# A change to a kernel

A Trainium2 kernel in raw Bass. Each change is traced through the code before it is run; then its result is given, and at the end why.

## The kernel

This version passes the check below. Parts that the changes do not touch are left out, as marked.

~~~python
from contextlib import ExitStack
import concourse.bass as bass
from concourse import mybir
from concourse.alu_op_type import AluOpType as ALU
ACT = mybir.ActivationFunctionType
F32 = mybir.dt.float32
F16 = mybir.dt.float16
I32 = mybir.dt.int32
AX = mybir.AxisListType
P = 128
BANK = 512
IMAGES, CH, SIDE, PATCH = 32, 3, 96, 16
GRID = SIDE // PATCH
EMB = 256
KE = EMB // P
TOK = GRID * GRID + 2
FEAT = CH * PATCH * PATCH
KF = FEAT // P
HALF = PATCH // 2
GI = 3
GT = GI * TOK
NG = -(-IMAGES // GI)
LAST_ROWS = (IMAGES - GI * (NG - 1)) * TOK
XIMG = 16
XROWS = XIMG * GRID
# ... lines 26 to 33 stand in the diff
NCH = NG // CG
LN_EPS = 1e-5
RSQRT_MAGIC = float(0x5F3759DF)
NEWTON_TURNS = 3
NEWTON_OPS = 3 * NEWTON_TURNS + 1
QUANT = 1.0 / 127.0
XSCALE = 2.0 ** 11
HSCALE = 2.0 ** -3
class Group:
    def __init__(self, i, c):
        self.n = 2 * i + c
        self.buf = c % 2
        self.turn = i + c // 2
        self.real = not isinstance(self.n, int) or 0 <= self.n < NG
def positive(n):
    return not isinstance(n, int) or n > 0
def vit_kernel(nc, x, cls_tok, w_emb, b_emb, cls_token, pos_emb, qkv_w, qkv_b, o_w, o_b,
               qn_w, qn_b, kn_w, kn_b, w_gate, w_up, w_down, out):
    with ExitStack() as ctx:
        def sb(name, shape, dt=F32):
            return ctx.enter_context(nc.sbuf_tensor(name, shape, dt))
        def sem(name):
            return ctx.enter_context(nc.semaphore(name))
        ident = sb("ident", [P, P])
        ident16 = sb("ident16", [P, P], F16)
        xrow = sb("xrow", [P, XTILES, CH, PATCH, GRID, PATCH])
        xcut = sb("xcut", [P, CH, 2, GRID, HALF * PATCH])
        xpt = sb("xpt", [P, KF, NG * GI, TOK])
        xs = sb("xs", [P, 2, KF, GT])
        wemb = sb("wemb", [P, CH, 2, EMB])
        wqkv_raw = sb("wqkv_raw", [P, QKV // P, EMB])
        wqkv = sb("wqkv", [P, KE, QKV])
        wo_raw = sb("wo_raw", [P, KE, EMB])
        wo = sb("wo", [P, KE, EMB])
        wmean = sb("wmean", [P, KE, 2 * HEADS])
        bqkv = sb("bqkv", [P, QKV])
        bmean = sb("bmean", [P, 2 * HEADS])
        bo = sb("bo", [P, EMB])
# ... lines 72 to 80 stand in the diff
        mv1 = sb("mv1", [P, 2, 2])
        ve1 = sb("ve1", [P, 2])
        rstd1 = sb("rstd1", [P, 2])
        xn1 = sb("xn1", [P, 2, EMB])
        x1t = sb("x1t", [P, 2, KE, GT])
        qk = sb("qk", [P, 2, 2 * EMB])
        sq = sb("sq", [P, 2 * EMB])
        ss = sb("ss", [P, 2, 2 * HEADS])
        ve_qk = sb("ve_qk", [P, 2 * HEADS])
        rstd_qk = sb("rstd_qk", [P, 2, 2 * HEADS])
        newton = sb("newton", [P, 2 * HEADS])
# ... lines 92 to 103 stand in the diff
        stats2 = sb("stats2", [P, 6])
        mv2 = sb("mv2", [P, 2])
        ve2 = sb("ve2", [P, 1])
        rstd2 = sb("rstd2", [P, 1])
        xn2 = sb("xn2", [P, EMB])
        x2hi = sb("x2hi", [P, KE, NG * GT], F16)
        x2lo = sb("x2lo", [P, KE, NG * GT], F16)
        wraw = xrow.rearrange("p t c a w b -> p t (c a w b)")[:, 0].bitcast(I32).rearrange("p (n e) -> p n e", n=3)
        w16 = sb("w16", [P, 3, MT * EMB], F16)
        wgt = sb("wgt", [P, KE, HID], F16)
        wut = sb("wut", [P, KE, HID], F16)
        wdt = sb("wdt", [P, MT, EMB], F16)
        sil = sb("sil", [P, 2, CG * GT])
# ... lines 117 to 125 stand in the diff
        rows_loaded, cols_loaded = sem("rows_loaded"), sem("cols_loaded")
        ident_zero, ident_ready, ident16_ready = sem("ident_zero"), sem("ident_ready"), sem("ident16_ready")
        rows_zeroed, xpt_zeroed, qm_zeroed = sem("rows_zeroed"), sem("xpt_zeroed"), sem("qm_zeroed")
        consts_ready, par_ready, tok_added, qkv_w_centred = sem("consts_ready"), sem("par_ready"), sem("tok_added"), sem("qkv_w_centred")
        means_done, bmeans_done, kln_ready = sem("means_done"), sem("bmeans_done"), sem("kln_ready")
        xcut_ready = sem("xcut_ready")
        xt_done, xt_evac_act, xt_evac_dve = sem("xt_done"), sem("xt_evac_act"), sem("xt_evac_dve")
        wt_done, wt_evac = sem("wt_done"), sem("wt_evac")
# ... lines 134 to 143 left out
        ve_qk_done, rstd_qk_done, qkn_done, qkt_evac = sem("ve_qk_done"), sem("rstd_qk_done"), sem("qkn_done"), sem("qkt_evac")
        max_done, sub_done, exp_done, sum_done = sem("max_done"), sem("sub_done"), sem("exp_done"), sem("sum_done")
        rsum_done, probs_ready, pt_evac, ot_evac = sem("rsum_done"), sem("probs_ready"), sem("pt_evac"), sem("ot_evac")
# ... lines 147 to 149 left out
        w16_ready, fwt_done, fwt_evac = sem("w16_ready"), sem("fwt_done"), sem("fwt_evac")
        gu_done, silu_done, hf_done = sem("gu_done"), sem("silu_done"), sem("hf_done")
        hhi_done, hlo_done, down_done = sem("hhi_done"), sem("hlo_done"), sem("down_done")
        y_ready, y_stored = sem("y_ready"), sem("y_stored")
# ... lines 154 to 172 stand in the diff
            x_dram = x.rearrange("b c (hp p1) w -> b hp c (p1 w)", p1=PATCH)
            xrow_flat = xrow.rearrange("p t c a w b -> p t c (a w b)")
            def load_x(t):
                for c in range(CH):
                    sp.dma_start(xrow_flat[0:XROWS, t, c], x_dram[t * XIMG:(t + 1) * XIMG, :, c]).then_inc(x_loaded[t], 16)
            load_x(0)
            sp.dma_start(wqkv_raw[:], qkv_w.rearrange("(t p) k -> p t k", p=P)).then_inc(wqkv_loaded, 16)
            sp.dma_start(wo_raw[:], o_w.rearrange("(t p) k -> p t k", p=P)).then_inc(wo_loaded, 16)
            w_dram = w_emb.rearrange("(h p c) e -> p h (c e)", h=2, p=P)
            for hh in range(2):
                sp.dma_start(wemb[:, :, hh, :], w_dram[:, hh].rearrange("p (c e) -> p c e", c=CH)).then_inc(wemb_loaded, 16)
            for n, v in enumerate((qn_w, qn_b, kn_w, kn_b)):
                sp.dma_start(lnp[:, n:n + 1], v.partition_broadcast(P // HD).rearrange("r (d a) -> r d a", a=1)).then_inc(cols_loaded, 16)
            load_x(1)
            sp.wait_ge(xcut_ready, KF)
            for n, w in enumerate((w_gate, w_up)):
                sp.dma_start(wraw[:, n].rearrange("p (t k) -> p t k", t=MT), w.rearrange("(t p) k -> p t k", p=P)).then_inc(ffn_loaded[n], 16)
            sp.dma_start(wraw[:, 2].rearrange("p (t k) -> p t k", t=KE), w_down.rearrange("(t p) k -> p t k", p=P)).then_inc(ffn_loaded[2], 16)
            def move_v(g):
# ... lines 192 to 194 left out
                sp.wait_ge(v_ready, count)
                sp.wait_ge(v2_free, count)
                for im in range(GI):
                    for hp in range(2):
# ... lines 199 to 205 stand in the diff
                sp.dma_start(out_rows[g * GT:g * GT + rows], h2[0:rows, g]).then_inc(y_stored, 16)
            sp.wait_ge(y_stored, 16 * NG)
        @block.gpsimd
        def _(pool):
            nc.gpsimd.memset(ident[:], 0.0).then_inc(ident_zero, 1)
            pool.wait_ge(ident_zero, 1)
            nc.gpsimd.affine_select(out=ident[:], in_=ident[:], compare_op=ALU.not_equal, fill=1.0, base=0,
                                    pattern=[[-1, P]], channel_multiplier=1).then_inc(ident_ready, 1)
            nc.gpsimd.memset(tok_pos[:], 0.0).then_inc(rows_zeroed, 1)
            nc.gpsimd.memset(xpt.rearrange("p k b t -> p k b t")[:, :, IMAGES:NG * GI, :], 0.0)
            nc.gpsimd.memset(xpt[:, :, 0:IMAGES, 0:2], 0.0).then_inc(xpt_zeroed, 1)
            nc.gpsimd.memset(mhalf[:], -0.5).then_inc(consts_ready, 1)
            nc.gpsimd.memset(qm[:], 0.0).then_inc(qm_zeroed, 1)
# ... lines 219 to 250 left out
            def norm_qk(g):
                if not g.real:
                    return
                pool.wait_ge(rstd_qk_done, g.n + 1)
                view = qk[0:GT, g.buf].rearrange("p (h d) -> p h d", d=HD)
                nc.gpsimd.tensor_tensor(view, view, rstd_qk[0:GT, g.buf].unsqueeze(2).to_broadcast([GT, 2 * HEADS, HD]),
                                        ALU.mult).then_inc(qkn_done, 1)
            def norm_probs(g):
# ... lines 259 to 261 left out
                view = prob[0:GT, g.buf].rearrange("p j h k -> p (j h) k")
                nc.gpsimd.tensor_tensor(view, view, rsum[0:GT, g.buf].unsqueeze(2).to_broadcast([GT, HEADS, TOK]),
                                        ALU.mult).then_inc(probs_ready, 1)
            pool.wait_ge(rows_loaded, 16 * (4 * GI + 2))
# ... lines 266 to 306 stand in the diff
            def embed(g):
                if not g.real:
# ... lines 309 to 315 stand in the diff
            def turn_xn1(g):
                if not g.real:
                    return
                pe.wait_ge(xn1_done, g.n + 1)
                for k in range(KE):
                    mm = pe.transpose(emb_ps[:, k * GT:(k + 1) * GT], xn1[0:GT, g.buf, k * P:(k + 1) * P], ident[0:GT, 0:GT])
                mm.then_inc(x1t_done, 1)
            def project_qkv(g):
# ... lines 324 to 326 left out
                if positive(g.n - 2):
                    pe.wait_ge(pt_evac, 2 * (g.n - 2))
                for k in range(KE):
                    pe.matmul(ptq_ps0[0:GT], x1t[:, g.buf, k], wqkv[:, k, 0:2 * EMB], start=(k == 0), stop=(k == KE - 1))
                for k in range(KE):
                    mm = pe.matmul(ptq_ps1[0:GT, 0:EMB], x1t[:, g.buf, k], wqkv[:, k, 2 * EMB:QKV], start=(k == 0), stop=(k == KE - 1))
                mm.then_inc(qkv_done, 1)
            def turn_qk(g):
# ... lines 335 to 337 left out
                if g.real and (not isinstance(g.n, int) or g.n + 1 < NG):
                    pe.wait_ge(x1t_evac, g.n + 2)
                for k in range(2 * KE):
                    mm = pe.transpose(emb_ps[:, k * GT:(k + 1) * GT], qk[0:GT, g.buf, k * P:(k + 1) * P], ident[0:GT, 0:GT])
                mm.then_inc(qkt_done, 1)
# ... lines 343 to 356 stand in the diff
                mm.then_inc(scores_done, 1)
            def turn_probs(g):
                if not g.real:
                    return
                pe.wait_ge(probs_ready, g.n + 1)
# ... lines 362 to 372 stand in the diff
                    return
                pe.wait_ge(pt_evac, 2 * (g.n + 1))
                pe.wait_ge(v_moved[g.buf], 16 * 2 * GI * (g.turn + 1))
                if positive(g.n):
# ... lines 377 to 386 stand in the diff
                    return
                pe.wait_ge(ot_evac, g.n + 1)
                for k in range(KE):
                    mm = pe.matmul(out_ps[0:GT, 0:EMB], ot[:, k], wo[:, k], start=(k == 0), stop=(k == KE - 1))
                mm.then_inc(o_done, 1)
            def turn_xn2(g):
# ... lines 393 to 395 left out
                for k in range(KE):
                    mm = pe.transpose(out_ps[:, k * GT:(k + 1) * GT], xn2[0:GT, k * P:(k + 1) * P], ident[0:GT, 0:GT])
                mm.then_inc(x2t_done, 1)
            def slot(i, s):
                embed(Group(i, s + 2))
                turn_probs(Group(i, s - 1))
                turn_xn2(Group(i, s - 2))
                scores(Group(i, s))
                turn_xn1(Group(i, s + 2))
                attend(Group(i, s - 1))
# ... lines 406 to 426 stand in the diff
            acc = (ptq_ps0, ptq_ps1, out_ps)
            def gate_up(c, m, groups):
                T = groups * GT
# ... lines 430 to 440 stand in the diff
            def down(c, m, groups):
                pe.wait_ge(hhi_done, c * MT + m + 1)
                pe.wait_ge(hlo_done, c * MT + m + 1)
                if m == 0 and positive(c):
                    pe.wait_ge(y_ready, c * CG)
                for q in range(groups):
                    for part in (hhi, hlo):
                        mm = pe.matmul(acc[q][0:GT, 0:EMB], part[:, m % 2, q * GT:(q + 1) * GT], wdt[:, m],
                                       start=(m == 0 and part is hhi), stop=(m == MT - 1 and part is hlo))
                mm.then_inc(down_done, 1)
            def chunk(c, groups):
                for m in range(MT):
# ... lines 453 to 455 left out
                down(c, MT - 1, groups)
            chunk(0, CG)
            with pe.Fori(1, NCH) as c:
                chunk(c, CG)
# ... lines 460 to 485 stand in the diff
            def load_xs(g):
                if not g.real:
                    return
                if positive(g.n - 1):
                    act.wait_ge(emb_done, g.n - 1)
                act.dma_start(xs[:, g.buf], xpt.rearrange("p k b t -> p k (b t)")[:, :, bass.ds(g.n * GT, GT)]).then_inc(xs_loaded[g.buf], 16)
            def evac_pt(g):
                if not g.real:
                    return
                if positive(g.n):
                    act.wait_ge(v2_free, g.n + 2)
                for b in range(2):
                    act.wait_ge(pt_done, 2 * g.n + b + 1)
                    nc.scalar.copy(pt[:, b * HG:(b + 1) * HG], (ptq_ps0, ptq_ps1)[b][0:PAIR, 0:HG * GT].rearrange("p (c t) -> p c t", c=HG)).then_inc(pt_evac, 1)
            def exponentials(g):
                if not g.real:
                    return
                act.wait_ge(sub_done, g.n + 1)
                view = prob[0:GT, g.buf].rearrange("p j h k -> p (j h k)")
                nc.scalar.activation(view, view, ACT.Exp, scale=float(HD) ** -0.5).then_inc(exp_done, 1)
            def evac_ot(g):
# ... lines 507 to 511 left out
                nc.scalar.copy(ot[:], out_ps[:, 0:KE * GT].rearrange("p (k t) -> p k t", k=KE)).then_inc(ot_evac, 1)
            def evac_x1t(g):
# ... lines 514 to 516 left out
                nc.scalar.copy(x1t[:, g.buf], emb_ps[:, 0:KE * GT].rearrange("p (k t) -> p k t", k=KE)).then_inc(x1t_evac, 1)
            def evac_qkt(g):
                if not g.real:
# ... lines 520 to 532 stand in the diff
                if not g.real:
                    return
                act.wait_ge(qk_ready, g.n + 1)
                if positive(g.n):
                    act.wait_ge(ss_done, g.n)
                nc.scalar.activation(sq[0:GT], qk[0:GT, g.buf], ACT.Square).then_inc(sq_done, 1)
            def high_x2(g):
# ... lines 540 to 542 left out
                nc.scalar.copy(x2hi[:, :, bass.ds(g.n * GT, GT)], out_ps[:, 0:KE * GT].rearrange("p (k t) -> p k t", k=KE)).then_inc(x2hi_done, 1)
            def slot(i, s):
                evac_pt(Group(i, s - 1))
                high_x2(Group(i, s - 2))
                evac_x1t(Group(i, s + 2))
                exponentials(Group(i, s))
                evac_ot(Group(i, s - 1))
# ... lines 550 to 572 stand in the diff
                    n = c * MT + m
                    act.wait_ge(gu_done, n + 1)
                    if positive(n - 1):
                        act.wait_ge(hf_done, n - 1)
                    nc.scalar.activation(sil[:, m % 2, 0:T], score_ps[:, m % 2, 0:T], ACT.Silu, scale=QUANT / XSCALE).then_inc(silu_done, 1)
# ... lines 578 to 580 left out
                    nc.scalar.copy(hhi[:, m % 2, 0:T], hf[:, m % 2, 0:T]).then_inc(hhi_done, 1)
            chunk(0, CG)
            with act.Fori(1, NCH) as c:
                chunk(c, CG)
            chunk(NCH, NG - NCH * CG)
        @block.vector
# ... lines 587 to 622 stand in the diff
            nc.vector.tensor_tensor(tok_add[0:GT], tok_add[0:GT], tok_pos[0:GT], ALU.add).then_inc(tok_added, 1)
            dve.wait_ge(bmeans_done, 1)
            nc.vector.tensor_scalar(bmean[0:GT], bmean[0:GT], 1.0 / HD, None, ALU.mult).then_inc(bmeans_done, 1)
# ... lines 626 to 650 stand in the diff
                    return
                dve.wait_ge(emb_done, g.n + 1)
                if positive(g.n - 1):
                    dve.wait_ge(res_ready, g.n - 1)
                nc.vector.tensor_tensor(h_emb[0:GT, g.buf], emb_ps[0:GT, 0:EMB], tok_add[0:GT], ALU.add).then_inc(h_ready, 1)
                dve.wait_ge(h_ready, g.n + 1)
                nc.vector.bn_stats(stats1[0:GT, g.buf], h_emb[0:GT, g.buf]).then_inc(stats1_done, 1)
            def token_variance(g):
                if not g.real:
                    return
                nc.vector.bn_aggr(mv1[0:GT, g.buf], stats1[0:GT, g.buf]).then_inc(mv1_done, 1)
                dve.wait_ge(mv1_done, g.n + 1)
                nc.vector.tensor_scalar(ve1[0:GT, g.buf:g.buf + 1], mv1[0:GT, g.buf, 1:2], LN_EPS, None, ALU.add).then_inc(ve1_done, 1)
            def sum_probs(g):
                if not g.real:
# ... lines 666 to 674 stand in the diff
                    return
                dve.wait_ge(rstd1_done, g.n + 1)
                if positive(g.n - 1):
                    dve.wait_ge(x1t_done, g.n - 1)
                nc.vector.tensor_scalar(xn1[0:GT, g.buf], h_emb[0:GT, g.buf], mv1[0:GT, g.buf, 0:1], rstd1[0:GT, g.buf:g.buf + 1],
                                        ALU.subtract, ALU.mult).then_inc(xn1_done, 1)
# ... lines 681 to 696 left out
            def norm_residual(g):
# ... lines 698 to 700 left out
                nc.vector.tensor_scalar(xn2[0:GT], hcur[0:GT], mv2[0:GT, 0:1], rstd2[0:GT], ALU.subtract, ALU.mult).then_inc(xn2_done, 1)
            def bias_qkv(g):
# ... lines 703 to 706 left out
                    dve.wait_ge(qkt_done, g.n - 1)
                nc.vector.tensor_tensor(qk[0:GT, g.buf], ptq_ps0[0:GT], bqkv[0:GT, 0:2 * EMB], ALU.add).then_inc(qk_ready, 1)
                if positive(g.turn):
# ... lines 710 to 720 stand in the diff
                if not g.real:
                    return
                y, half, v = rstd_qk[0:GT, g.buf], newton[0:GT], ve_qk[0:GT]
                base = g.n * NEWTON_OPS
                dve.wait_ge(ve_qk_done, g.n + 1)
                if positive(g.n - 1):
                    dve.wait_ge(qkn_done, g.n - 1)
                nc.vector.tensor_scalar(half.bitcast(I32), v.bitcast(I32), 1, None, ALU.arith_shift_right).then_inc(newton_done, 1)
                dve.wait_ge(newton_done, base + 1)
                nc.vector.tensor_scalar(y.bitcast(I32), half.bitcast(I32), -1.0, RSQRT_MAGIC, ALU.mult, ALU.add).then_inc(newton_done, 1)
                for t in range(NEWTON_TURNS):
                    dve.wait_ge(newton_done, base + 3 * t + 2)
                    nc.vector.scalar_tensor_tensor(out=half, in0=y, scalar=-0.5, in1=y, op0=ALU.mult, op1=ALU.mult).then_inc(newton_done, 1)
                    dve.wait_ge(newton_done, base + 3 * t + 3)
                    nc.vector.tensor_tensor(half, half, v, ALU.mult).then_inc(newton_done, 1)
                    dve.wait_ge(newton_done, base + 3 * t + 4)
                    nc.vector.scalar_tensor_tensor(out=y, in0=half, scalar=1.5, in1=y, op0=ALU.add, op1=ALU.mult)\
                        .then_inc(newton_done if t < NEWTON_TURNS - 1 else rstd_qk_done, 1)
            def low_x2(g):
# ... lines 740 to 742 left out
                nc.vector.tensor_tensor(x2lo[:, :, bass.ds(g.n * GT, GT)], out_ps[:, 0:KE * GT].rearrange("p (k t) -> p k t", k=KE),
                                        x2hi[:, :, bass.ds(g.n * GT, GT)], ALU.subtract).then_inc(x2lo_done, 1)
            def slot(i, s):
                embedded, attended = Group(i, s + 2), Group(i, s - 1)
                embed_tokens(embedded)
                if embedded.real:
# ... lines 749 to 769 stand in the diff
                T = groups * GT
                for m in range(MT):
                    n = c * MT + m
# ... lines 773 to 779 stand in the diff
                dve.wait_ge(down_done, (c + 1) * MT)
                for q in range(groups):
                    row = h2[0:GT, c * CG + q]
                    nc.vector.scalar_tensor_tensor(out=row, in0=acc[q][0:GT, 0:EMB], scalar=QUANT / HSCALE,
                                                   in1=row, op0=ALU.mult, op1=ALU.add).then_inc(y_ready, 1)
            chunk(0, CG)
            with dve.Fori(1, NCH) as c:
                chunk(c, CG)
            chunk(NCH, NG - NCH * CG)
# ... lines 789 to 805 left out
~~~

## The check

Each version is built for the chip and then run in the instruction-level simulator with its race detector on. The run must end, and the outputs must be finite and agree with the reference within bounds. A version can fail by a data race, a semaphore race, a deadlock, NaN or inf, wrong values, a read of memory that it has not written, or a refusal by the build. The simulator fills memory that was never written with NaN and refuses most reads of bytes that still belong to an earlier tile. The race detector takes semaphore waits and drains, with what follows from them, as order. Queue order serves between TensorE's matmuls and transposes, except in the row-tile case below; on another engine it does not order a compute instruction's write after an earlier compute instruction's read, whatever the distance. It also counts as data races, when nothing orders them, two engines on one PSUM bank and 32-partition quadrant, reads included; two matmuls from different row tiles of one tiling mode into one bank and quadrant; and two Pool instructions in which different Q7 cores both read or both write the same 16 partitions, the cores being counted from each operand's start partition. A wait on an engine's compute instruction covers its earlier compute instructions. Most reads of SBUF or PSUM bytes last written under another tensor's name are refused, padding included.

## Change 1, to the kernel above

~~~diff
--- before.py
+++ after.py
@@ -26,8 +26,10 @@
 XTILES = IMAGES // XIMG
 HEADS, HD = 16, 16
 QKV = 3 * EMB
-HG = 4
+HG = 2
+HR = P // HG // HD
 PAIR = 2 * TOK
+NPAIR = HEADS // 2
 HID = 768
 MT = HID // P
 CG = 3
@@ -72,9 +74,9 @@
         tok_pos = sb("tok_pos", [P, EMB])
         tok_add = sb("tok_add", [P, EMB])
         lnp = sb("lnp", [P, 4])
-        par = sb("par", [P, 2])
-        klnw = sb("klnw", [P, 2])
-        klnb = sb("klnb", [P, 2])
+        par = sb("par", [P, HR])
+        klnw = sb("klnw", [P, HR])
+        klnb = sb("klnb", [P, HR])
         mhalf = sb("mhalf", [P, 1])
         h_emb = sb("h_emb", [P, 2, EMB])
         stats1 = sb("stats1", [P, 2, 6])
@@ -92,12 +94,12 @@
         vt = sb("vt", [P, 2, 2, HD, HEADS // 2])
         v2 = sb("v2", [PAIR, 2, GI, 2 * HD, HEADS // 2])
         qm = sb("qm", [P, KE, GI * (GT + TOK)])
-        k2 = sb("k2", [P, KE, 2, GT])
-        prob = sb("prob", [P, 2, HG, 2 * 2, TOK])
+        k2 = sb("k2", [P, KE, HR, GT])
+        prob = sb("prob", [P, 2, HG, KE * HR, TOK])
         smax = sb("smax", [P, 2, HEADS])
         ssum = sb("ssum", [P, 2, HEADS])
         rsum = sb("rsum", [P, 2, HEADS])
-        pt = sb("pt", [PAIR, HG * 2, GT])
+        pt = sb("pt", [PAIR, NPAIR, GT])
         ot = sb("ot", [P, KE, GT])
         h2 = sb("h2", [P, NG, EMB])
         hcur = sb("hcur", [P, EMB])
@@ -117,9 +119,12 @@
         hf = sb("hf", [P, 2, CG * GT])
         hhi = sb("hhi", [P, 2, CG * GT], F16)
         hlo = sb("hlo", [P, 2, CG * GT], F16)
-        ps = [ctx.enter_context(nc.psum_tensor(f"ps{b}", [P, BANK], F32)) for b in range(4, 8)]
+        def bank(name):
+            return ctx.enter_context(nc.psum_tensor(name, [P, BANK], F32))
         score_ps = ctx.enter_context(nc.psum_tensor("score_ps", [P, HG, BANK], F32))
-        ptq_ps0, ptq_ps1, out_ps, emb_ps = ps
+        spare_ps = ctx.enter_context(nc.psum_tensor("spare_ps", [P, 2, BANK], F32))
+        ptq_ps0, ptq_ps1, out_ps, emb_ps = bank("ptq_ps0"), bank("ptq_ps1"), bank("out_ps"), bank("emb_ps")
+        x_banks = [score_ps[:, 0], score_ps[:, 1], spare_ps[:, 0], spare_ps[:, 1]]
         x_loaded = [sem(f"x_loaded{t}") for t in range(XTILES)]
         wemb_loaded, wqkv_loaded, wo_loaded = sem("wemb_loaded"), sem("wqkv_loaded"), sem("wo_loaded")
         ffn_loaded = [sem(f"ffn_loaded{i}") for i in range(3)]
@@ -154,19 +159,29 @@
         out_rows = out.rearrange("b t e -> (b t) e")
         FW_SETS = MT * KE
         FW_BATCH = 4
+        QKT_EVACS = 1 + HR
         XT_WP = 3
         XT_BATCHES = KF * (GRID // XT_WP)
         W_BATCHES = (QKV // P) * KE // 4 + KE * KE // 4
         AHEAD, BEHIND = 2, 2
         steady = (NG - AHEAD - BEHIND) // 2
-        def slots(eng, run_slot):
+        def x_bank(n):
+            return x_banks[n % 4] if n < XT_BATCHES else x_banks[2 + n % 2]
+        def slots(eng, run_slot, before_slot):
             for s in range(-AHEAD, BEHIND):
+                before_slot.get(s, lambda: None)()
                 run_slot(0, s)
             with eng.Fori(0, steady) as i:
                 run_slot(i, BEHIND)
                 run_slot(i, BEHIND + 1)
             for s in range(BEHIND + 2 * steady, NG + BEHIND):
                 run_slot(0, s)
+        def x_turned(n):
+            return x_bank(n)[:, 0:XT_WP * XROWS].rearrange("p (wp b hp) -> p wp b hp", wp=XT_WP, b=XIMG)
+        def x_patches(n):
+            t, f, w0 = n // XT_BATCHES, n % XT_BATCHES // (GRID // XT_WP), n % (GRID // XT_WP) * XT_WP
+            tokens = xpt[:, f, t * XIMG:(t + 1) * XIMG, 2:TOK]
+            return tokens.rearrange("p b (hp wp) -> p wp b hp", wp=GRID)[:, w0:w0 + XT_WP]
         block = ctx.enter_context(nc.Block())
         @block.sync
         def _(sp):
@@ -199,7 +214,7 @@
                         sp.dma_start(v2[hp * TOK:(hp + 1) * TOK, g.buf, im, hp * HD:(hp + 1) * HD], vt[im * TOK:(im + 1) * TOK, g.buf, hp]).then_inc(v_moved[g.buf], 16)
             def slot(i, s):
                 move_v(Group(i, s + 1))
-            slots(sp, slot)
+            slots(sp, slot, {})
             for g in range(NG):
                 sp.wait_ge(y_ready, g + 1)
                 rows = GT if g < NG - 1 else LAST_ROWS
@@ -266,41 +281,44 @@
             def slot(i, s):
                 rstd_of_tokens(Group(i, s + 2))
                 residual(Group(i, s + 2))
+                norm_qk(Group(i, s + 1))
                 norm_probs(Group(i, s))
                 rstd_of_residual(Group(i, s - 1))
-                norm_qk(Group(i, s + 2))
                 keep_residual(Group(i, s - 1))
-            slots(pool, slot)
+            def cast_ffn_weights():
+                for w in range(3):
+                    pool.wait_ge(ffn_loaded[w], 16)
+                    nc.gpsimd.tensor_copy(w16[:, w], wraw[:, w]).then_inc(w16_ready, 1)
+            slots(pool, slot, {1: cast_ffn_weights})
         @block.tensor
         def _(pe):
             pe.wait_ge(ident_ready, 1)
-            n = 0
-            for t in range(XTILES):
+            def turn_x(t):
+                n = t * XT_BATCHES
                 for f in range(KF):
                     pe.wait_ge(xcut_ready, t * KF + f + 1)
                     for w0 in range(0, GRID, XT_WP):
-                        bank = score_ps[:, n % HG]
-                        if n >= HG:
-                            pe.wait_ge(xt_evac_act if n % 2 == 0 else xt_evac_dve, (n - HG) // 2 + 1)
+                        used = n - 4 if t == 0 else n - 2
+                        if used >= 0:
+                            pe.wait_ge(xt_evac_dve if used % 2 else xt_evac_act, used // 2 + 1)
                         for w in range(XT_WP):
-                            src = xcut[0:XROWS, f // 2, f % 2, w0 + w]
-                            mm = pe.transpose(bank[:, w * XROWS:(w + 1) * XROWS], src, ident[0:XROWS, 0:XROWS])
+                            mm = pe.transpose(x_bank(n)[:, w * XROWS:(w + 1) * XROWS], xcut[0:XROWS, f // 2, f % 2, w0 + w],
+                                              ident[0:XROWS, 0:XROWS])
                         mm.then_inc(xt_done, 1)
                         n += 1
-                if t == 0:
-                    pe.wait_ge(wqkv_loaded, 16)
-                    pe.wait_ge(wo_loaded, 16)
-                    m = 0
-                    for raw, tiles in ((wqkv_raw, QKV // P), (wo_raw, KE)):
-                        for k in range(KE):
-                            for r0 in range(0, tiles, 3 if tiles > KE else 2):
-                                step = 3 if tiles > KE else 2
-                                if m >= 2:
-                                    pe.wait_ge(wt_evac, m - 1)
-                                for r in range(step):
-                                    mm = pe.transpose(ps[m % 2][:, r * P:(r + 1) * P], raw[:, r0 + r, k * P:(k + 1) * P], ident[:])
-                                mm.then_inc(wt_done, 1)
-                                m += 1
+            turn_x(0)
+            pe.wait_ge(wqkv_loaded, 16)
+            pe.wait_ge(wo_loaded, 16)
+            m = 0
+            for raw, tiles, step in ((wqkv_raw, QKV // P, 3), (wo_raw, KE, KE)):
+                for k in range(KE):
+                    for r0 in range(0, tiles, step):
+                        if m >= 2:
+                            pe.wait_ge(wt_evac, m - 1)
+                        for r in range(step):
+                            mm = pe.transpose((ptq_ps0, ptq_ps1)[m % 2][:, r * P:(r + 1) * P], raw[:, r0 + r, k * P:(k + 1) * P], ident[:])
+                        mm.then_inc(wt_done, 1)
+                        m += 1
             pe.wait_ge(wemb_loaded, 32)
             pe.wait_ge(qkv_w_centred, 3)
             pe.wait_ge(wt_evac, 6)
@@ -309,7 +327,7 @@
                     return
                 pe.wait_ge(xs_loaded[g.buf], 16 * (g.turn + 1))
                 if positive(g.n - 1):
-                    pe.wait_ge(qkt_evac, 3 * (g.n - 1))
+                    pe.wait_ge(qkt_evac, QKT_EVACS * (g.n - 1))
                 for f in range(KF):
                     mm = pe.matmul(emb_ps[0:GT, 0:EMB], xs[:, g.buf, f], wemb[:, f // 2, f % 2], start=(f == 0), stop=(f == KF - 1))
                 mm.then_inc(emb_done, 1)
@@ -343,14 +361,14 @@
             def scores(g):
                 if not g.real:
                     return
-                pe.wait_ge(qkt_evac, 3 * (g.n + 1))
+                pe.wait_ge(qkt_evac, QKT_EVACS * (g.n + 1))
                 if positive(g.n):
                     pe.wait_ge(sub_done, g.n)
                 for a in range(KE):
                     for im in range(GI):
                         for j in range(HG):
-                            rows = slice(j * 32, (j + 1) * 32)
-                            mm = pe.matmul(score_ps[0:GT, j, a * PAIR:(a + 1) * PAIR],
+                            rows = slice(j * (P // HG), (j + 1) * (P // HG))
+                            mm = pe.matmul(score_ps[0:GT, j, a * HR * TOK:(a + 1) * HR * TOK],
                                            qm[rows, a, im * GT:(im + 1) * GT],
                                            k2[rows, a, :, im * TOK:(im + 1) * TOK],
                                            start=(im == 0), stop=(im == GI - 1))
@@ -362,11 +380,10 @@
                 if not isinstance(g.n, int) or g.n + 2 < NG:
                     pe.wait_ge(qk_ready, g.n + 3)
                     pe.wait_ge(v_ready, g.n + 3)
-                for c in range(2 * HG):
-                    bank = ptq_ps0 if c < HG else ptq_ps1
+                for c in range(NPAIR):
                     src = prob[0:GT, g.buf].rearrange("p j h k -> p (j h k)")[:, c * PAIR:(c + 1) * PAIR]
-                    mm = pe.transpose(bank[0:PAIR, (c % HG) * GT:(c % HG + 1) * GT], src, ident[0:GT, 0:GT])
-                    if c % HG == HG - 1:
+                    mm = pe.transpose((ptq_ps0, ptq_ps1)[c // 4][0:PAIR, (c % 4) * GT:(c % 4 + 1) * GT], src, ident[0:GT, 0:GT])
+                    if c % 4 == 3:
                         mm.then_inc(pt_done, 1)
             def attend(g):
                 if not g.real:
@@ -377,10 +394,11 @@
                     pe.wait_ge(x2lo_done, g.n)
                 for a in range(KE):
                     for im in range(GI):
-                        for j in range(HG):
-                            mm = pe.matmul(out_ps[j * 32:(j + 1) * 32, a * GT + im * TOK:a * GT + (im + 1) * TOK],
-                                           v2[:, g.buf, im, :, a * HG + j],
-                                           pt[:, 2 * j + a, im * TOK:(im + 1) * TOK], start=True, stop=True)
+                        for c in range(NPAIR // KE):
+                            at = (c // 2) * (2 * KE) + a * 2 + c % 2
+                            mm = pe.matmul(out_ps[c * 32:(c + 1) * 32, a * GT + im * TOK:a * GT + (im + 1) * TOK],
+                                           v2[:, g.buf, im, :, a * (NPAIR // KE) + c],
+                                           pt[:, at, im * TOK:(im + 1) * TOK], start=True, stop=True)
                 mm.then_inc(v2_free, 1)
             def project_out(g):
                 if not g.real:
@@ -406,21 +424,22 @@
                 turn_qk(Group(i, s + 1))
                 project_qkv(Group(i, s + 2))
                 project_out(Group(i, s - 1))
-            slots(pe, slot)
-            pe.wait_ge(ident16_ready, 1)
-            pe.wait_ge(w16_ready, 3)
-            for b in range(3 * FW_SETS // FW_BATCH):
-                if b == 0:
-                    pe.wait_ge(sub_done, NG)
-                if b >= 2:
-                    pe.wait_ge(fwt_evac, b - 1)
-                bank = score_ps[:, b % 2].bitcast(F16)
-                for q in range(FW_BATCH):
-                    n = b * FW_BATCH + q
-                    w, n = n // FW_SETS, n % FW_SETS
-                    src = w16[:, w, n * P:(n + 1) * P]
-                    mm = pe.transpose(bank[:, q * P:(q + 1) * P], src, ident16[:])
-                mm.then_inc(fwt_done, 1)
+            def turn_ffn_weights():
+                pe.wait_ge(ident16_ready, 1)
+                pe.wait_ge(w16_ready, 3)
+                for b in range(3 * FW_SETS // FW_BATCH):
+                    if b == 0:
+                        pe.wait_ge(xt_evac_act, XTILES * XT_BATCHES // 2)
+                        pe.wait_ge(xt_evac_dve, XTILES * XT_BATCHES // 2)
+                    if b >= 2:
+                        pe.wait_ge(fwt_evac, b - 1)
+                    for q in range(FW_BATCH):
+                        w, n = divmod(b * FW_BATCH + q, FW_SETS)
+                        src = w16[:, w, n * P:(n + 1) * P]
+                        mm = pe.transpose(spare_ps[:, b % 2].bitcast(F16)[:, q * P:(q + 1) * P], src, ident16[:])
+                    mm.then_inc(fwt_done, 1)
+            slots(pe, slot, {0: lambda: turn_x(1), 1: turn_ffn_weights})
+            pe.wait_ge(sub_done, NG)
             pe.wait_ge(fwt_evac, 3 * FW_SETS // FW_BATCH)
             pe.wait_ge(x2lo_done, NG)
             pe.wait_ge(pt_evac, 2 * NG)
@@ -430,11 +449,11 @@
                 n = c * MT + m
                 if positive(n - 1):
                     pe.wait_ge(hf_done, n - 1)
-                for b, w in ((m % 2, wgt), (2 + m % 2, wut)):
+                for gate_or_up, w in ((score_ps, wgt), (spare_ps, wut)):
                     step = 0
                     for k in range(KE):
                         for part in (x2hi, x2lo):
-                            mm = pe.matmul(score_ps[:, b, 0:T], w[:, k, m * P:(m + 1) * P], part[:, k, bass.ds(c * (CG * GT), T)],
+                            mm = pe.matmul(gate_or_up[:, m % 2, 0:T], w[:, k, m * P:(m + 1) * P], part[:, k, bass.ds(c * (CG * GT), T)],
                                            start=(step == 0), stop=(step == 2 * KE - 1))
                             step += 1
                 mm.then_inc(gu_done, 1)
@@ -460,26 +479,19 @@
             chunk(NCH, NG - NCH * CG)
         @block.scalar
         def _(act):
-            n = 0
-            for t in range(XTILES):
-                for f in range(KF):
-                    for w0 in range(0, GRID, XT_WP):
-                        if n % 2 == 0:
-                            act.wait_ge(xt_done, n + 1)
-                            nc.scalar.copy(
-                                xpt[:, f, t * XIMG:(t + 1) * XIMG, 2:TOK].rearrange("p b (hp wp) -> p wp b hp", wp=GRID)[:, w0:w0 + XT_WP],
-                                score_ps[:, n % HG, 0:XT_WP * XROWS].rearrange("p (wp b hp) -> p wp b hp", wp=XT_WP, b=XIMG),
-                            ).then_inc(xt_evac_act, 1)
-                        n += 1
-                if t == 0:
-                    for m in range(4):
-                        act.wait_ge(wt_done, m + 1)
-                        nc.scalar.copy(wqkv[:, m // 2, (m % 2) * 3 * P:(m % 2 + 1) * 3 * P], ps[m % 2][:, 0:3 * P]).then_inc(wt_evac, 1)
-                    for m in range(4, 6):
-                        act.wait_ge(wt_done, m + 1)
-                        nc.scalar.copy(wo[:, m - 4], ps[m % 2][:, 0:EMB]).then_inc(wt_evac, 1)
-            act.wait_ge(xt_evac_act, XTILES * XT_BATCHES // 2)
-            act.wait_ge(xt_evac_dve, XTILES * XT_BATCHES // 2)
+            def evac_x(t):
+                for n in range(t * XT_BATCHES, (t + 1) * XT_BATCHES, 2):
+                    act.wait_ge(xt_done, n + 1)
+                    nc.scalar.copy(x_patches(n), x_turned(n)).then_inc(xt_evac_act, 1)
+            evac_x(0)
+            for m in range(4):
+                act.wait_ge(wt_done, m + 1)
+                nc.scalar.copy(wqkv[:, m // 2, (m % 2) * 3 * P:(m % 2 + 1) * 3 * P], (ptq_ps0, ptq_ps1)[m % 2][:, 0:3 * P]).then_inc(wt_evac, 1)
+            for m in range(4, 6):
+                act.wait_ge(wt_done, m + 1)
+                nc.scalar.copy(wo[:, m - 4], (ptq_ps0, ptq_ps1)[m % 2][:, 0:EMB]).then_inc(wt_evac, 1)
+            act.wait_ge(xt_evac_act, XT_BATCHES // 2)
+            act.wait_ge(xt_evac_dve, XT_BATCHES // 2)
             act.wait_ge(xpt_zeroed, 1)
             act.wait_ge(kln_ready, 1)
             act.wait_ge(qm_zeroed, 1)
@@ -520,13 +532,11 @@
                     return
                 act.wait_ge(qkt_done, g.n + 1)
                 for a in range(KE):
-                    nc.scalar.activation(qm[:, a].rearrange("p (i c) -> p i c", i=GI)[:, :, 0:TOK],
-                                         emb_ps[:, a * GT:(a + 1) * GT].rearrange("p (i t) -> p i t", i=GI),
-                                         ACT.Identity, bias=lnp[:, 1:2], scale=lnp[:, 0:1]).then_inc(qkt_evac, 1) if a == KE - 1 else \
-                        nc.scalar.activation(qm[:, a].rearrange("p (i c) -> p i c", i=GI)[:, :, 0:TOK],
-                                             emb_ps[:, a * GT:(a + 1) * GT].rearrange("p (i t) -> p i t", i=GI),
-                                             ACT.Identity, bias=lnp[:, 1:2], scale=lnp[:, 0:1])
-                for p in range(2):
+                    cp = nc.scalar.activation(qm[:, a].rearrange("p (i c) -> p i c", i=GI)[:, :, 0:TOK],
+                                              emb_ps[:, a * GT:(a + 1) * GT].rearrange("p (i t) -> p i t", i=GI),
+                                              ACT.Identity, bias=lnp[:, 1:2], scale=lnp[:, 0:1])
+                cp.then_inc(qkt_evac, 1)
+                for p in range(HR):
                     nc.scalar.activation(k2[:, :, p], emb_ps[:, KE * GT:2 * KE * GT].rearrange("p (a t) -> p a t", a=KE),
                                          ACT.Identity, bias=klnb[:, p:p + 1], scale=klnw[:, p:p + 1]).then_inc(qkt_evac, 1)
             def squares(g):
@@ -550,23 +560,25 @@
                 evac_qkt(Group(i, s + 1))
                 load_xs(Group(i, s + 3))
                 squares(Group(i, s + 2))
+            def evac_later_x():
+                evac_x(1)
+                act.wait_ge(xt_evac_act, XTILES * XT_BATCHES // 2)
+                act.wait_ge(xt_evac_dve, XTILES * XT_BATCHES // 2)
+            def evac_ffn_weights():
+                for b in range(3 * FW_SETS // FW_BATCH):
+                    act.wait_ge(fwt_done, b + 1)
+                    w, n = divmod(b * FW_BATCH, FW_SETS)
+                    src = spare_ps[:, b % 2].bitcast(F16)[:, 0:FW_BATCH * P]
+                    if w < 2:
+                        dst = (wgt, wut)[w].rearrange("p k (m c) -> p m k c", c=P)[:, n // KE:(n + FW_BATCH) // KE]
+                        nc.scalar.copy(dst, src.rearrange("p (m k c) -> p m k c", k=KE, c=P)).then_inc(fwt_evac, 1)
+                    else:
+                        for q in range(FW_BATCH):
+                            k, m = divmod(n + q, MT)
+                            cp = nc.scalar.copy(wdt[:, m, k * P:(k + 1) * P], src[:, q * P:(q + 1) * P])
+                        cp.then_inc(fwt_evac, 1)
             load_xs(Group(0, 0))
-            slots(act, slot)
-            for b in range(3 * FW_SETS // FW_BATCH):
-                act.wait_ge(fwt_done, b + 1)
-                w, n = divmod(b * FW_BATCH, FW_SETS)
-                src = score_ps[:, b % 2].bitcast(F16)[:, 0:FW_BATCH * P]
-                if w < 2:
-                    m = n // KE
-                    dst = (wgt, wut)[w].rearrange("p k (m c) -> p m k c", c=P)[:, m:m + FW_BATCH // KE]
-                    src = src.rearrange("p (m k c) -> p m k c", k=KE, c=P)
-                else:
-                    for q in range(FW_BATCH):
-                        k, m = divmod(n + q, MT)
-                        cp = nc.scalar.copy(wdt[:, m, k * P:(k + 1) * P], src[:, q * P:(q + 1) * P])
-                    cp.then_inc(fwt_evac, 1)
-                    continue
-                nc.scalar.copy(dst, src).then_inc(fwt_evac, 1)
+            slots(act, slot, {0: evac_later_x, 1: evac_ffn_weights})
             def chunk(c, groups):
                 T = groups * GT
                 for m in range(MT):
@@ -587,36 +599,29 @@
         def _(dve):
             dve.wait_ge(ident_ready, 1)
             nc.vector.tensor_copy(ident16[:], ident[:]).then_inc(ident16_ready, 1)
-            for p in range(2):
-                cols = ident.rearrange("p (j q d) -> p j q d", q=2, d=HD)[:, :, p]
+            for p in range(HR):
+                cols = ident.rearrange("p (j q d) -> p j q d", q=HR, d=HD)[:, :, p]
                 nc.vector.tensor_reduce(par[:, p:p + 1], cols, AX.XY, ALU.add).then_inc(par_ready, 1)
-            n = 0
-            for t in range(XTILES):
+            def cut_and_evac_x(t):
                 dve.wait_ge(x_loaded[t], 16 * CH)
                 for f in range(KF):
                     if t > 0:
                         dve.wait_ge(xt_done, XT_BATCHES * (t - 1) + 2 * (f + 1))
                     nc.vector.tensor_copy(xcut[0:XROWS, f // 2, f % 2].rearrange("p w (a b) -> p a w b", b=PATCH),
                                           xrow[0:XROWS, t, f // 2, (f % 2) * HALF:(f % 2 + 1) * HALF]).then_inc(xcut_ready, 1)
-                for f in range(KF):
-                    for w0 in range(0, GRID, XT_WP):
-                        if n % 2 == 1:
-                            dve.wait_ge(xt_done, n + 1)
-                            nc.vector.tensor_copy(
-                                xpt[:, f, t * XIMG:(t + 1) * XIMG, 2:TOK].rearrange("p b (hp wp) -> p wp b hp", wp=GRID)[:, w0:w0 + XT_WP],
-                                score_ps[:, n % HG, 0:XT_WP * XROWS].rearrange("p (wp b hp) -> p wp b hp", wp=XT_WP, b=XIMG),
-                            ).then_inc(xt_evac_dve, 1)
-                        n += 1
-                if t == 0:
-                    dve.wait_ge(wt_evac, 4)
-                    for k in range(KE):
-                        nc.vector.tensor_reduce(wmean[:, k], wqkv[:, k, 0:2 * EMB].rearrange("p (h d) -> p h d", d=HD), AX.X, ALU.add).then_inc(means_done, 1)
-                    for k in range(KE):
-                        view = wqkv[:, k, 0:2 * EMB].rearrange("p (h d) -> p h d", d=HD)
-                        dve.wait_ge(means_done, KE + k if k else KE)
-                        nc.vector.tensor_scalar(wmean[:, k], wmean[:, k], 1.0 / HD, None, ALU.mult).then_inc(means_done, 1)
-                        dve.wait_ge(means_done, KE + k + 1)
-                        nc.vector.tensor_tensor(view, view, wmean[:, k].unsqueeze(2).to_broadcast([P, 2 * HEADS, HD]), ALU.subtract).then_inc(qkv_w_centred, 1)
+                for n in range(t * XT_BATCHES + 1, (t + 1) * XT_BATCHES, 2):
+                    dve.wait_ge(xt_done, n + 1)
+                    nc.vector.tensor_copy(x_patches(n), x_turned(n)).then_inc(xt_evac_dve, 1)
+            cut_and_evac_x(0)
+            dve.wait_ge(wt_evac, 4)
+            for k in range(KE):
+                nc.vector.tensor_reduce(wmean[:, k], wqkv[:, k, 0:2 * EMB].rearrange("p (h d) -> p h d", d=HD), AX.X, ALU.add).then_inc(means_done, 1)
+            for k in range(KE):
+                view = wqkv[:, k, 0:2 * EMB].rearrange("p (h d) -> p h d", d=HD)
+                dve.wait_ge(means_done, KE + k)
+                nc.vector.tensor_scalar(wmean[:, k], wmean[:, k], 1.0 / HD, None, ALU.mult).then_inc(means_done, 1)
+                dve.wait_ge(means_done, KE + k + 1)
+                nc.vector.tensor_tensor(view, view, wmean[:, k].unsqueeze(2).to_broadcast([P, 2 * HEADS, HD]), ALU.subtract).then_inc(qkv_w_centred, 1)
             dve.wait_ge(rows_loaded, 16 * (4 * GI + 2))
             bview = bqkv[0:GT, 0:2 * EMB].rearrange("p (h d) -> p h d", d=HD)
             nc.vector.tensor_reduce(bmean[0:GT], bview, AX.X, ALU.add).then_inc(bmeans_done, 1)
@@ -626,25 +631,22 @@
             dve.wait_ge(bmeans_done, 2)
             nc.vector.tensor_tensor(bview, bview, bmean[0:GT].unsqueeze(2).to_broadcast([GT, 2 * HEADS, HD]), ALU.subtract).then_inc(qkv_w_centred, 1)
             dve.wait_ge(cols_loaded, 16 * 4)
-            dve.wait_ge(par_ready, 2)
+            dve.wait_ge(par_ready, HR)
             nc.vector.tensor_scalar(klnw[:], par[:], lnp[:, 2:3], None, ALU.mult)
             nc.vector.tensor_scalar(klnb[:], par[:], lnp[:, 3:4], None, ALU.mult).then_inc(kln_ready, 1)
-            for w in range(3):
-                dve.wait_ge(ffn_loaded[w], 16)
-                nc.vector.tensor_copy(w16[:, w], wraw[:, w]).then_inc(w16_ready, 1)
             dve.wait_ge(tok_added, 1)
             dve.wait_ge(qkv_w_centred, 3)
             def shift_scores(g):
                 if not g.real:
                     return
-                view = score_ps[0:GT, :, 0:KE * PAIR].rearrange("p j (h k) -> p j h k", k=TOK)
+                view = score_ps[0:GT, :, 0:KE * HR * TOK].rearrange("p j (h k) -> p j h k", k=TOK)
                 dve.wait_ge(scores_done, g.n + 1)
                 nc.vector.tensor_reduce(smax[0:GT, g.buf].rearrange("p (j h) -> p j h", j=HG), view, AX.X, ALU.max).then_inc(max_done, 1)
                 dve.wait_ge(max_done, g.n + 1)
                 if positive(g.n - 1):
                     dve.wait_ge(pt_done, 2 * (g.n - 1))
                 nc.vector.tensor_tensor(prob[0:GT, g.buf], view,
-                                        smax[0:GT, g.buf].rearrange("p (j h) -> p j h", j=HG).unsqueeze(3).to_broadcast([GT, HG, 4, TOK]),
+                                        smax[0:GT, g.buf].rearrange("p (j h) -> p j h", j=HG).unsqueeze(3).to_broadcast([GT, HG, KE * HR, TOK]),
                                         ALU.subtract).then_inc(sub_done, 1)
             def embed_tokens(g):
                 if not g.real:
@@ -666,9 +668,7 @@
                     return
                 dve.wait_ge(exp_done, g.n + 1)
                 nc.vector.tensor_reduce(ssum[0:GT, g.buf], prob[0:GT, g.buf].rearrange("p j h k -> p (j h) k"), AX.X, ALU.add).then_inc(sum_done, 1)
-            def invert_sums(g):
-                if not g.real:
-                    return
+                dve.wait_ge(sum_done, g.n + 1)
                 nc.vector.reciprocal(rsum[0:GT, g.buf], ssum[0:GT, g.buf]).then_inc(rsum_done, 1)
             def norm_tokens(g):
                 if not g.real:
@@ -710,11 +710,14 @@
                     dve.wait_ge(v_moved[g.buf], 16 * 2 * GI * g.turn)
                 nc.vector.tensor_tensor(vt[0:GT, g.buf].rearrange("p q d c -> p q c d"), ptq_ps1[0:GT, 0:EMB].rearrange("p (c q d) -> p q c d", q=2, d=HD),
                                         bqkv[0:GT, 2 * EMB:QKV].rearrange("p (c q d) -> p q c d", q=2, d=HD), ALU.add).then_inc(v_ready, 1)
-            def variance_qk(g):
+            def sum_squares(g):
                 if not g.real:
                     return
                 dve.wait_ge(sq_done, g.n + 1)
                 nc.vector.tensor_reduce(ss[0:GT, g.buf], sq[0:GT].rearrange("p (h d) -> p h d", d=HD), AX.X, ALU.add).then_inc(ss_done, 1)
+            def variance_qk(g):
+                if not g.real:
+                    return
                 dve.wait_ge(ss_done, g.n + 1)
                 nc.vector.tensor_scalar(ve_qk[0:GT], ss[0:GT, g.buf], 1.0 / HD, LN_EPS, ALU.mult, ALU.add).then_inc(ve_qk_done, 1)
             def rstd_heads(g):
@@ -749,21 +752,19 @@
                     dve.wait_ge(stats1_done, embedded.n + 1)
                 low_x2(Group(i, s - 2))
                 token_variance(embedded)
+                rstd_heads(Group(i, s + 1))
                 norm_tokens(embedded)
                 shift_scores(Group(i, s))
                 sum_probs(Group(i, s))
                 bias_qkv(embedded)
-                variance_qk(embedded)
                 add_attention(attended)
                 if attended.real:
                     dve.wait_ge(stats2_done, attended.n + 1)
-                if Group(i, s).real:
-                    dve.wait_ge(sum_done, Group(i, s).n + 1)
-                invert_sums(Group(i, s))
+                sum_squares(embedded)
                 residual_variance(attended)
-                rstd_heads(embedded)
+                variance_qk(embedded)
                 norm_residual(attended)
-            slots(dve, slot)
+            slots(dve, slot, {0: lambda: cut_and_evac_x(1)})
             dve.wait_ge(h2_kept, NG)
             acc = (ptq_ps0, ptq_ps1, out_ps)
             def chunk(c, groups):
@@ -773,7 +774,7 @@
                     dve.wait_ge(silu_done, n + 1)
                     if positive(n - 1):
                         dve.wait_ge(hhi_done, n - 1)
-                    nc.vector.scalar_tensor_tensor(out=hf[:, m % 2, 0:T], in0=score_ps[:, 2 + m % 2, 0:T], scalar=QUANT / XSCALE * HSCALE,
+                    nc.vector.scalar_tensor_tensor(out=hf[:, m % 2, 0:T], in0=spare_ps[:, m % 2, 0:T], scalar=QUANT / XSCALE * HSCALE,
                                                    in1=sil[:, m % 2, 0:T], op0=ALU.mult, op1=ALU.mult).then_inc(hf_done, 1)
                     dve.wait_ge(hhi_done, n + 1)
                     nc.vector.tensor_tensor(hlo[:, m % 2, 0:T], hf[:, m % 2, 0:T], hhi[:, m % 2, 0:T], ALU.subtract).then_inc(hlo_done, 1)
~~~

### Trace

1. The diff, in its order.
- Constants: `HG` 4→2, new `HR = P // HG // HD` = 4, `NPAIR` = 8.
- `par`, `klnw`, `klnb` become `[P, 4]`.
- `k2` becomes `[P, 2, 4, GT]`, `prob` `[P, 2, 2, 8, TOK]`, `pt` `[PAIR, NPAIR, GT]`.
- PSUM: `score_ps` 2 banks, new `spare_ps` 2 banks, four single banks, list `x_banks`.
- Helpers `QKT_EVACS` = 5, `x_bank`, `x_turned`, `x_patches`; `slots` gains `before_slot`.
- Pool: `norm_qk` moves to group s+1; the FFN cast moves here, before slot 1.
- PE: `turn_x(0)` up front, `turn_x(1)` before slot 0, `turn_ffn_weights` before slot 1; `scores`, `turn_probs`, `attend` reindexed; gate and up use `score_ps` and `spare_ps`.
- ACT: `evac_x`, `evac_later_x`, `evac_ffn_weights`; `evac_qkt` loops over `HR`.
- DVE: four `par` columns, `cut_and_evac_x`, new views in `shift_scores`, `sum_probs` merged with the reciprocal, `variance_qk` split, `rstd_heads` moved to s+1, `hf` reads `spare_ps`.

2. Sizes. TOK = 38, GT = 114, PAIR = 76, NG = 11, KF = 6, XT_BATCHES = 12. PSUM takes 2 + 2 + 4 = 8 banks, the whole memory as the Trainium skill gives it in "PSUM — Partial Sum Buffer". SBUF growth is about 2·2·114·4 = 1824 bytes a partition for `k2`, plus small columns. `pt` had HG·2 = 8 blocks and still has NPAIR = 8. `prob` stays at 16·38 columns a buffer. The total is not formed here, and the growth is small.

3. Masks. `ident.rearrange("p (j q d) -> p j q d", q=HR, d=HD)[:, :, p]` has j = 2, q = 4, d = 16. The sum for column p is 1 on partitions with (partition // 16) % 4 = p. `dve.wait_ge(par_ready, HR)` waits for all four. `klnw` and `klnb` are written over all four columns before `kln_ready`, which ACT awaits. `evac_qkt` then reads `klnb[:, p:p + 1]` for p = 0..3. All written.

4. Scores. `rows` is 0:64 or 64:128, so two row tiles are used. Tile j writes `score_ps[0:GT, j, ...]`, so each row tile has its own bank. Columns for a = 0 are 0:152 and for a = 1 are 152:304, under 512. The operand `k2[rows, a, :, im*38:(im+1)*38]` gives 4·38 = 152 columns. Accumulation for one (a, j) runs over im = 0..2 with `start` at im = 0. Do the two groups of one bank overlap in time? The loop over a is outermost, so a = 0 ends before a = 1 starts, and their columns are disjoint. Clean. The waits `QKT_EVACS * (g.n + 1)` = 5, 10, ... match one increment for qm and four for k2.

5. x transposes. In `turn_x(0)`, n = 4 gives used = 0 and waits `xt_evac_act` ≥ 1; n = 11 gives used = 7 and waits `xt_evac_dve` ≥ 4. In `turn_x(1)`, n = 12 uses `spare_ps[:, 0]` with used = 10, so `xt_evac_act` ≥ 6, and n = 13 uses `spare_ps[:, 1]` with `xt_evac_dve` ≥ 6. At n = 23, used = 21 and the wait is 11. These cover the previous holder of each bank. The score banks' last x batches, 8 and 9, are covered by those same waits before `scores(0)` in slot 0.

6. Is image data for group 5 present when loaded? `load_xs(Group(i, s + 3))` reaches group 5 (images 15..17) in slot 2. `evac_later_x` runs on ACT before slot 0 and waits for both evacuation counts at 12. Covered.

7. Can the new hooks deadlock? Before slot 0, DVE cuts, PE turns and ACT evacuates, each after its slot -1, and nothing there needs slot 0. Before slot 1, Pool casts after `ffn_loaded`; SP issued those loads after `xcut_ready` = 6, before its own slots. PE waits `w16_ready` ≥ 3 and ACT waits `fwt_done`. Pool's slot 0 depends only on slot 0 work of the others. No cycle appears. `wraw` over `xrow` tile 0 is written only after all six cuts.

8. Reordered q/k statistics. `variance_qk(n+1)` rewrites `ve_qk` at the end of a slot, after `rstd_heads(n)`; the last read of `v` there is closed by `newton_done` at base + 10. `half` is last read by the op that raises `rstd_qk_done`; later self-waits of DVE such as `max_done` cover it before the next Newton run. The reciprocal now waits `sum_done`. Ordered.

9. Probabilities. `turn_probs` runs `for c in range(NPAIR)`: c = 0..3 go to `ptq_ps0` columns c·114, and c = 4..7 to `ptq_ps1` columns (c − 4)·114, with `pt_done` after c = 3 and c = 7. Each bank therefore holds four blocks, 456 columns.

10. Who moves these to `pt`? ACT's `evac_pt` is printed and is in no hunk: `nc.scalar.copy(pt[:, b * HG:(b + 1) * HG], (ptq_ps0, ptq_ps1)[b][0:PAIR, 0:HG * GT]...c=HG))`. It still uses `HG`, now 2. For b = 0 it writes `pt[:, 0:2]` from columns 0:228 of `ptq_ps0`. For b = 1 it writes `pt[:, 2:4]` from columns 0:228 of `ptq_ps1`. Shapes agree, so the build has no complaint, and `pt_evac` still rises by two a group.

11. Who reads `pt`? `attend` uses `at = (c // 2) * (2 * KE) + a * 2 + c % 2`. For a = 0: c = 0, 1, 2, 3 gives 0, 1, 4, 5. For a = 1: 2, 3, 6, 7. The mapping itself is right: j = c // 2, and head pair a·4 + c matches `v2`. The reads span blocks 0..7, while blocks 4..7 were never written. Could another line write `pt[:, 4:8]`? `evac_pt` is the only printed writer, and `sb("pt", ...)` is its own tensor. So in `attend(0)`, slot 1, the third matmul (a = 0, im = 0, c = 2) reads `pt[:, 4, 0:38]`, which is unwritten. Blocks 2 and 3 moreover hold pairs 4 and 5 instead of 2 and 3, which would be wrong values by itself.

12. Remaining places. FFN transposes go to `spare_ps` after both `xt_evac` counts reach 12. Gate and up use `score_ps[:, m % 2]` and `spare_ps[:, m % 2]` after `sub_done` = NG and `fwt_evac` = 9, and DVE reads the matching `spare_ps` half. These are consistent.

13. Weighing. Nothing earlier in the trace breaks: the waits balance and the banks are disjoint. The certain fault, on every schedule, is the read of unwritten `pt` blocks in the first `attend`. The simulator's fill there is NaN, so a report of NaN is the near alternative, but the fault met first is the unwritten read itself. The mixed-up blocks 2 and 3 come behind it. The forecast is failure by a read of memory never written.

Verdict before the run: it reads memory that it has not written, or goes out of bounds (chance of passing: 2 in 100).

### Result

The version read memory that it had not written, or went out of bounds.

~~~text
RuntimeError: Attempt to read data for sbuf tensor pt (id: 49) accessed memory that's uninitialized
~~~

## Trying a fix

Steps 10 and 11 of the trace found this fault. The message's tensor `pt` is the one that `evac_pt` fills only in blocks 0 to 3, since `HG` is now 2, while `attend(0)` reads block 4. The id 49 is only the simulator's label for it.

~~~diff
--- before.py
+++ after.py
@@ -509,5 +509,5 @@
                 for b in range(2):
                     act.wait_ge(pt_done, 2 * g.n + b + 1)
-                    nc.scalar.copy(pt[:, b * HG:(b + 1) * HG], (ptq_ps0, ptq_ps1)[b][0:PAIR, 0:HG * GT].rearrange("p (c t) -> p c t", c=HG)).then_inc(pt_evac, 1)
+                    nc.scalar.copy(pt[:, b * 4:(b + 1) * 4], (ptq_ps0, ptq_ps1)[b][0:PAIR, 0:4 * GT].rearrange("p (c t) -> p c t", c=4)).then_inc(pt_evac, 1)
             def exponentials(g):
                 if not g.real:
~~~

Each copy now moves the four blocks, 456 columns, that `turn_probs` put in its bank, so blocks 0 to 7 of `pt` are written and each holds the pair that `at` names. No count, wait or tensor size changes. The remaining risk is a second fault, hidden so far because the run stopped in the first `attend`: a race in the reordered slots or a left-out line that still uses `HG`. The printed waits balance, so a pass is likely. Chance of passing: 88 in 100.

The patched version passed the check.

The run confirms that filling all eight blocks of `pt` is enough to pass the check; the patched version was not run on a chip. The patch cures the fault: each block that `attend` reads is now written, with the pair that `at` expects. It adds no wait and gives up no part of the change. The literal 4 could be `NPAIR // 2`, in the same line.

## Why change 1 failed

The deciding rule is that memory may not be read before it is written; it comes from the check. Before the change `HG` was 4, which was also the number of transposed blocks per PSUM bank, so the line in `evac_pt` filled all eight blocks. By the code a chip would be harmed too (not run): blocks 4 to 7 would hold whatever lay there, and blocks 2 and 3 would hold the transposes that `turn_probs` numbers c = 4 and 5, which are head pairs 2 and 3, where `attend` expects head pairs 4 and 5.

The trace in hindsight. The forecast was right. Steps 10 and 11 decided it, and they hold. Step 2 left the space total open; the run got past the build, which settles it. The message names `pt` but no block, so the exact matmul is likely and not shown. The wrong values that step 11 names, pairs 4 and 5 in blocks 2 and 3 as `turn_probs` counts them by `c`, are gone from the patched version, which passed.

To carry over. When a constant that served several meanings is given a new value, as `HG` was, check each remaining use in lines the diff does not touch, and compare the blocks a copy fills with the blocks its reader indexes.
